# A change to a kernel

A Trainium2 kernel in raw Bass. Each change is traced through the code before it is run; then its result is given, and at the end why.

## The inputs

From the reference program:

~~~python
kernel_name = 'mk_seq_preln_d1_jaxref_r4_5c19c4'
~~~

The reference program's inputs, by name, type and shape:

~~~text
L0_attn_x: float32 [16, 512, 512]
L0_attn_Wq: float32 [256, 512]
L0_attn_Wk: float32 [256, 512]
L0_attn_Wv: float32 [512, 512]
L0_attn_Wog: float32 [512, 512]
L0_attn_Wig: float32 [8, 512]
L0_attn_big: float32 [8]
L0_attn_Wfg: float32 [8, 512]
L0_attn_bfg: float32 [8]
L0_attn_gamma: float32 [8, 64]
L0_attn_Wout: float32 [512, 512]
L0_ffn_w1: float32 [2048, 512]
L0_ffn_b1: float32 [2048]
L0_ffn_w2: float32 [512, 2048]
L0_ffn_b2: float32 [512]
~~~

## The kernel

This version passes the check below. Parts that the changes do not touch are left out, as marked.

~~~python
from contextlib import ExitStack
import concourse.bass as bass
from concourse import mybir
F32 = mybir.dt.float32
F16 = mybir.dt.float16
I32 = mybir.dt.int32
ALU = mybir.AluOpType
ACT = mybir.ActivationFunctionType
AX = mybir.AxisListType
RMAX = bass.bass_isa.ReduceOp.max
RADD = bass.bass_isa.ReduceOp.add
P = 128
# ... lines 13 to 20 left out
def at(b, per, k):
    return b * per + k
# ... lines 23 to 31 left out
def block_program(nc, x, Wq, Wk, Wv, Wog, Wig, big, Wfg, bfg, gamma, Wout, w1, b1, w2, b2, out):
    B, S, D = x.shape
    QK, DV_ALL = Wq.shape[0], Wv.shape[0]
    NH, DHV = gamma.shape
    DQ = QK // NH
    FF = w1.shape[0]
# ... lines 38 to 40 left out
    HG = NH * DQ // P
    H4 = NH // HG
# ... lines 43 to 47 left out
    UNITS = FF * D // (P * D)
# ... lines 49 to 51 left out
    assert (T, KD, HG, QK, DV_ALL) == (4, 4, 2, 256, D)
    HEADS = [g * H4 + h for h in range(H4) for g in range(HG)]
# ... lines 54 to 62 left out
    with ExitStack() as ctx:
# ... lines 64 to 67 left out
        def sem(name):
            return ctx.enter_context(nc.semaphore(name))
# ... lines 70 to 88 left out
        asum = sb("asum", [P, UNITS // 2])
        thr = sb("thr", [P, 4])
# ... lines 91 to 96 left out
        qT = sb("qT", [P, HG, S])
        kT = sb("kT", [P, HG, S])
        qw = sb("qw", [P, HG, LATE])
        fcol = sb("fcol", [P, HG, T - 1])
# ... lines 101 to 104 left out
        cst = sb("cst", [P, T - 1, HG, H4 * VA])
# ... lines 106 to 111 left out
        mean2, dif2, dev2, ve2, rstd2 = (sb(n + "2", [P, T]) for n in ("mean", "dif", "dev", "ve", "rstd"))
        den, hsum, hvar, hinv = (sb(n, [P, NH]) for n in ("den", "hsum", "hvar", "hinv"))
        gu, gl = g32[0:NH, 0, :], g32[0:NH, 1, :]
        gi, gf = kT[0:NH, 0, :], kT[0:NH, 1, :]
        th, ge = qT[0:GROWS, 0, :], qT[0:NH, 1, :]
        cent = [kT[:, i, :] for i in range(2)]
        hog = [qT[:, i, :] for i in range(2)]
        square = ktok[:, 0:2, :]
        kq_parts = (cst[:, :, :, :].rearrange("p a g n -> p (a g n)")[:, 0:HG * S].bitcast(F16)
                    .rearrange("p (a g s) -> p a g s", a=2, g=HG))
        kst = hoT[:, :, :, :].rearrange("p a k s -> p (a k) s")
        def qst(b):
            return xres[:, :, :].bitcast(F16).rearrange("p t (a s) -> p (t a) s", s=S) if isinstance(b, int) and b == 0 \
                else gT[:, HI, NF - NH:NF, :]
        rows = gT[:, :, :, :].bitcast(F32).rearrange("p a n s -> p (a n s)").rearrange("p (n s) -> p n s", s=D)
        pa, pf, ps, ph = pb("pa"), pb("pf"), pb("ps"), pb("ph")
        s_wload = [sem(f"s_wload{g}") for g in range(5)]
        s_small = sem("s_small")
        s_w12 = [[sem(f"s_w{w}load{n}") for n in range(4)] for w in (1, 2)]
        s_const = sem("s_const")
        s_ident = sem("s_ident")
        s_pchain = sem("s_pchain")
        s_dchain = sem("s_dchain")
        s_amax = sem("s_amax")
        s_allmax = sem("s_allmax")
        s_scales = sem("s_scales")
        s_whi = sem("s_whi")
        s_wfill = sem("s_wfill")
        s_wfree = [sem(f"s_wfree{n}") for n in range(4)]
        s_abs = sem("s_abs")
# ... lines 142 to 148 stand in the diff
        r_stored, w_stored = sem("r_stored"), sem("w_stored")
        r_loaded = [sem(f"r_loaded{g}") for g in range(HG)]
        w_loaded = sem("w_loaded")
        out_stored = [sem(f"out_stored{t}") for t in range(T)]
        pa_fill, pf_fill, ps_fill, ph_fill = sem("pa_fill"), sem("pf_fill"), sem("ps_fill"), sem("ph_fill")
        pa_free = [sem("pa_free0"), sem("pa_free1")]
        pf_free = [sem("pf_free0"), sem("pf_free1")]
        ps_free = [sem("ps_free0"), sem("ps_free1")]
        ph_free = sem("ph_free")
        dve_l, dve_a = sem("dve_l"), sem("dve_a")
        pool_a = sem("pool_a")
        var1, var2 = sem("var1"), sem("var2")
        rstd1_ok, rstd2_ok = sem("rstd1_ok"), sem("rstd2_ok")
        xn_ok, xn2_ok = sem("xn_ok"), sem("xn2_ok")
        x_hi, x2_hi = sem("x_hi"), sem("x2_hi")
        gate_dve, gate_act = sem("gate_dve"), sem("gate_act")
        r_ok = sem("r_ok")
        masked = sem("masked")
        d_ok = sem("d_ok")
        qw_ok, fcol_ok = sem("qw_ok"), sem("fcol_ok")
        k_ok, kq_ok = sem("k_ok"), sem("kq_ok")
        c_ok = sem("c_ok")
        sq_ok = sem("sq_ok")
        hvar_ok = sem("hvar_ok")
        hn_ok = sem("hn_ok")
        ho_hi, ho_lo = sem("ho_hi"), sem("ho_lo")
        x1b_ok = sem("x1b_ok")
        g_hi, gs_ok = sem("g_hi"), sem("gs_ok")
        sig_ok = sem("sig_ok")
        def skipped(b, use):
# ... lines 179 to 188 left out
        PF_SETUP = UNITS // 2
# ... lines 190 to 193 left out
        def per_head(ap, n):
            return ap.rearrange("p (a h) -> p a h", h=H4).unsqueeze(3).to_broadcast([P, HG, H4, n])
        def heads(j):
            return ph[:, :, 0:H4 * VA].rearrange("p a (h v) -> p a h v", v=VA)[:, :, :, 0:DHV]
        def by_head(ap):
            return ap.rearrange("p (a h v) -> p a h v", a=HG, h=H4)
# ... lines 200 to 204 left out
        def low(u):
            return x2T[:, LO, u % 4, :]
# ... lines 207 to 210 left out
        def _(sp):
            sp.dma_start(xin[:, :, :], x[0].rearrange("(t p) d -> p t d", p=P)).then_inc(x_loaded, 16)
            for g, parts in enumerate(((Wq, Wk), (Wv,), (Wog,), (Wout,))):
                n = 4 * g
                for w in parts:
                    k = w.shape[0] // P
                    sp.dma_start(rows[:, n:n + k, :], w.rearrange("(n p) d -> p n d", p=P)).then_inc(s_wload[g], 16)
# ... lines 218 to 234 left out
            def gate_rows(b):
                sp.wait_ge(r_ok, at(b, 1, 1))
                sp.dma_start(gate_r[b], th[0:NH, :]).then_inc(r_stored, 16)
                sp.wait_ge(gate_act, at(b, 5, 4))
                sp.dma_start(gate_w[b], ge[:, 0:LATE]).then_inc(w_stored, 16)
                if not (isinstance(b, int) and b == 0):
                    sp.wait_ge(ph_fill, at(b, PH_USES, 0))
                sp.wait_ge(r_stored, at(b, 16, 16))
                for g in range(HG):
# ... lines 244 to 246 left out
                sp.wait_ge(w_stored, at(b, 16, 16))
                for h in range(H4):
                    for g in range(HG):
# ... lines 250 to 261 left out
            for n in range(4):
                sp.wait_ge(s_tern, 4 * (n + 1))
                sp.dma_start(rows[:, 4 * n:4 * n + 4, :],
# ... lines 265 to 273 left out
            store(B - 2)
            store(B - 1)
            for t in range(T):
                sp.wait_ge(out_stored[t], 16 * B)
        @block.gpsimd
        def _(pool):
            nc.gpsimd.memset(gate_bias[:, :], 0.0)
            nc.gpsimd.memset(th, 0.0).then_inc(s_const, 1)
            nc.gpsimd.memset(ident[:, :], 0.0)
            nc.gpsimd.memset(causal[:, :], 0.0)
            nc.gpsimd.memset(own_head[:, :], 1.0)
            nc.gpsimd.memset(one[:, :], 1.0)
            nc.gpsimd.memset(stack[:, :], 0.0)
            nc.gpsimd.memset(amax[:, :], 0.0)
            nc.gpsimd.memset(half[:, :], -0.5)
            nc.gpsimd.memset(vaug[:, :, :, DHV:VA], 1.0).then_inc(s_pchain, 1)
            pool.wait_ge(s_pchain, 1)
            nc.gpsimd.affine_select(out=ident[:, :], in_=ident[:, :], compare_op=ALU.not_equal, fill=1.0,
                                    base=0, pattern=[[-1, P]], channel_multiplier=1)
            nc.gpsimd.affine_select(out=causal[:, :], in_=causal[:, :], compare_op=ALU.is_ge, fill=MASKED,
                                    base=0, pattern=[[1, P]], channel_multiplier=-1)
            nc.gpsimd.affine_select(out=own_head[:, :], in_=own_head[:, :], compare_op=ALU.is_ge, fill=0.0,
                                    base=0, pattern=[[-DQ, H4]], channel_multiplier=1).then_inc(s_pchain, 1)
            pool.wait_ge(s_pchain, 2)
            nc.gpsimd.affine_select(out=own_head[:, :], in_=own_head[:, :], compare_op=ALU.is_ge, fill=0.0,
                                    base=DQ - 1, pattern=[[DQ, H4]], channel_multiplier=-1)
            nc.gpsimd.tensor_copy(ident16[:, :], ident[:, :]).then_inc(s_ident, 1)
            def w_sum(n):
                pool.wait_ge(s_asum, n + 1)
                nc.gpsimd.partition_all_reduce(thr[:, 1:2], thr[:, 0:1], P, RADD).then_inc(s_allsum, 1)
# ... lines 304 to 316 stand in the diff
                        pool.wait_ge(r_loaded[n // 2], at(b, 16, 16))
                    rows_of = dec[:, 2 * n:2 * n + 2, :].rearrange("p h (t s) -> p (h t) s", s=P)
                    nc.gpsimd.tensor_tensor(rows_of, rows_of,
                                            causal[:, :].unsqueeze(1).to_broadcast([P, 2 * T, P]),
                                            ALU.add).then_inc(masked, 1)
            def weigh_queries(b):
                pool.wait_ge(fcol_ok, at(b, 1, 1))
                pool.wait_ge(pa_free[(U_Q + 1) % 2], pa_done(b, U_Q + 1))
                pool.wait_ge(pa_free[U_Q % 2], pa_done(b, U_Q))
                nc.gpsimd.tensor_tensor(qw[:, :, :], qw[:, :, :], qT[:, :, P:S], ALU.mult).then_inc(qw_ok, 1)
            def head_norm(b, j):
                pool.wait_ge(hvar_ok, at(b, T, j + 1))
                nc.gpsimd.tensor_tensor(hinv[:, :], hvar[:, :], half[:, :], ALU.pow).then_inc(pool_a, 1)
                pool.wait_ge(pool_a, at(b, POOL_A, j + 1))
                hc = by_head(cent[j % 2])
                nc.gpsimd.tensor_tensor(hc, hc, per_head(hinv[:, :], DHV), ALU.mult).then_inc(hn_ok, 1)
            def gated_lo(b, j):
                pool.wait_ge(ho_hi, at(b, T, j + 1))
                nc.gpsimd.tensor_tensor(hoT[:, LO, :, tok(j)], hog[j % 2].rearrange("p (k s) -> p k s", s=P),
                                        hoT[:, HI, :, tok(j)], ALU.subtract).then_inc(ho_lo, 1)
            def residual_bias(b, t):
                use = U_Y[t]
                pool.wait_ge(pa_free[use % 2], pa_done(b, use))
                if not (isinstance(b, int) and b == 0):
                    pool.wait_ge(out_stored[t], at(b, 16, 0))
                nc.gpsimd.tensor_tensor(x1b[:, t, :], xres[:, t, :], b2r[:, :], ALU.add).then_inc(x1b_ok, 1)
            def layer_norm2(b):
                pool.wait_ge(var2, at(b, 1, 1))
                nc.gpsimd.tensor_tensor(rstd2[:, :], ve2[:, :], half[:, 0:T], ALU.pow).then_inc(rstd2_ok, 1)
            layer_norm(0)
            pool.wait_ge(s_amax, 1)
            nc.gpsimd.partition_all_reduce(pow2[:, :], amax[:, :], P, RMAX).then_inc(s_allmax, 1)
            def sequence(b, ahead):
                if ahead:
                    layer_norm(b + 1)
                first = isinstance(b, int) and b == 0
# ... lines 353 to 380 stand in the diff
            sequence(0, True)
            with pool.Fori(1, B - 1) as b:
                sequence(b, True)
            sequence(B - 1, False)
        @block.scalar
        def _(act):
            def weights_hi():
                act.wait_ge(s_scales, 1)
                for n in range(W_BANKS):
                    g, k = divmod(n, KD)
                    act.wait_ge(s_wfill, n + 1)
                    if g < 4:
                        nc.scalar.activation(wT[:, HI, k, g * D:(g + 1) * D], wbank[n % 4], ACT.Copy,
                                             scale=wscale[:, g:g + 1]).then_inc(s_whi, 1)
                    else:
                        nc.scalar.activation(wgT[:, HI, :, :], wbank[n % 4][:, 0:KD * GROWS].rearrange("p (k r) -> p k r", r=GROWS),
                                             ACT.Copy, scale=wscale[:, W_GATE:W_GATE + 1]).then_inc(s_whi, 1)
            def load_w1():
                for n in range(4):
                    act.wait_ge(s_wfree[n], W_READ[n])
# ... lines 401 to 408 stand in the diff
                        act.wait_ge(gate_act, 5)
                    else:
                        act.wait_ge(s_abs, UNITS // 2 * w + n)
                    if w == 1 and n == 0:
                        act.wait_ge(s_asum, 1)
                    nc.scalar.activation(g32[:, :, :], rows[:, 2 * n:2 * n + 2, :], ACT.Abs,
                                         accum_out=asum[:, n:n + 1]).then_inc(s_abs, 1)
            def ternary_out(w, pairs):
                for q in pairs:
                    act.wait_ge(s_ufill, UNITS // 2 * w + q + 1)
                    if w == 0:
                        dst = w1T[:, :, 2 * q * P:(2 * q + 2) * P].rearrange("p k (u c) -> p u k c", c=P)
                        src = pair_bank(q)
                    else:
                        dst = w2T[:, 8 * (q % 2):8 * (q % 2) + 8, q // 2 * P:(q // 2 + 1) * P]
                        src = pair_bank(q).rearrange("p u k c -> p (u k) c")
                    nc.scalar.activation(dst, src, ACT.Copy).then_inc(pf_free[q % 2], 1)
            def split_hi(b, ks):
                for k in ks:
                    when, use = x_use(b, k)
                    act.wait_ge(pa_fill, pa_filled(when, use))
                    nc.scalar.activation(xT[:, HI, k, :], pa[:, use % 2, :], ACT.Copy,
                                         scale=X_SCALE).then_inc(x_hi, 1)
            def gates(b):
                act.wait_ge(pa_fill, pa_filled(b, U_GATE))
                nc.scalar.activation(th, pa[0:GROWS, U_GATE % 2, :], ACT.Tanh, bias=gate_bias[:, 0:1],
                                     scale=evac[0:GROWS, W_GATE:W_GATE + 1]).then_inc(pa_free[U_GATE % 2], 1)
                act.wait_ge(gate_dve, at(b, 4, 1))
                nc.scalar.activation(ge, ge, ACT.Exp).then_inc(gate_act, 1)
                value(b, 0)
                act.wait_ge(gate_dve, at(b, 4, 2))
                nc.scalar.activation(gl, gu, ACT.Ln).then_inc(gate_act, 1)
                value(b, 1)
                value(b, 2)
                act.wait_ge(gate_dve, at(b, 4, 3))
                nc.scalar.activation(stack[32:32 + NH, :], gu, ACT.Exp, scale=-1.0).then_inc(gate_act, 1)
                act.wait_ge(gate_dve, at(b, 4, 4))
                nc.scalar.activation(ge[:, 0:LATE], ge[:, 0:LATE], ACT.Exp).then_inc(gate_act, 1)
                nc.scalar.activation(stack[64:64 + NH, 0:LATE], gf[:, 0:LATE], ACT.Exp).then_inc(gate_act, 1)
                value(b, 3)
            def value(b, t):
                use = U_V + t
                act.wait_ge(pa_fill, pa_filled(b, use))
                nc.scalar.activation(vaug[:, t, :, 0:DHV], pa[:, use % 2, :].rearrange("p (h v) -> p h v", v=DHV),
                                     ACT.Copy, scale=evac[:, W_V:W_V + 1]).then_inc(pa_free[use % 2], 1)
            def output_gate(b, *ns):
                for n in ns:
                    use = U_O + n
                    act.wait_ge(pa_fill, pa_filled(b, use))
                    nc.scalar.activation(sigT[:, n, :], pa[:, use % 2, :], ACT.Copy,
                                         scale=evac[:, W_O:W_O + 1]).then_inc(pa_free[use % 2], 1)
            def sigmoids(b):
                for n in (U_O + 2, U_O + 3):
                    act.wait_ge(pa_free[n % 2], pa_done(b, n))
                nc.scalar.activation(sigT[:, :, :], sigT[:, :, :], ACT.Sigmoid).then_inc(sig_ok, 1)
            def gate_columns(b):
# ... lines 465 to 480 stand in the diff
                                         scale=evac[:, W_GELU:W_GELU + 1]).then_inc(pa_free[use % 2], 1)
            def decay(b, first):
                act.wait_ge(masked, at(b, NH // 2, first // 2 + 1))
                if first == 0:
                    act.wait_ge(ph_free, at(b, PH_USES, U_GT + 1))
                for h in (first, first + 1):
                    for j in range(T):
                        last = nc.scalar.activation(dec[:, h, tok(j)], dec[:, h, tok(j)], ACT.Exp,
                                                    bias=gtok[:, j, ROW_C, h:h + 1])
                    last.then_inc(d_ok, 1)
            def split2_hi(fb, ks):
                for k in ks:
                    act.wait_ge(pf_fill, at(fb, PF_USES, U_T2 + k + 1))
                    nc.scalar.activation(x2T[:, HI, k, :], pf[:, (U_T2 + k) % 2, :], ACT.Copy,
                                         scale=X_SCALE).then_inc(x2_hi, 1)
            def gelu(fb, f):
                use = U_F1 + f
                act.wait_ge(pf_fill, at(fb, PF_USES, use + 1))
                if f >= 2:
                    act.wait_ge(gs_ok, at(fb, NF, f - 1))
                if f == 0:
                    act.wait_ge(gate_act, at(fb, 5, 5))
                nc.scalar.activation(g32[:, f % 2, :], pf[:, use % 2, :], ACT.Gelu, bias=b1c[:, f:f + 1],
                                     scale=1.0 / X_SCALE).then_inc(pf_free[use % 2], 1)
                act.wait_ge(pf_free[use % 2], pf_done(fb, use))
                nc.scalar.activation(gT[:, HI, f, :], g32[:, f % 2, :], ACT.Copy,
                                     scale=wscale[:, W_GELU:W_GELU + 1]).then_inc(g_hi, 1)
            def squares(b, j):
                act.wait_ge(ph_free, at(b, PH_USES, U_H + j + 1))
                nc.scalar.activation(square, cent[j % 2].rearrange("p (a s) -> p a s", a=2), ACT.Square).then_inc(sq_ok, 1)
            def gated_hi(b, j):
                use = U_HT[j]
                act.wait_ge(pa_free[use % 2], pa_done(b, use))
                nc.scalar.activation(hoT[:, HI, :, tok(j)], hog[j % 2].rearrange("p (k s) -> p k s", s=P),
# ... lines 515 to 526 stand in the diff
                    if run_f and n >= 2:
                        split2_hi(fb, (2 * n - 4, 2 * n - 3))
                if run_f:
# ... lines 530 to 558 stand in the diff
            sequence(0, None, True)
            with act.Fori(1, B - 1) as b:
                sequence(b, b - 1, True)
            sequence(B - 1, B - 2, False)
            split2_hi(B - 1, range(KD))
            act.wait_ge(gs_ok, at(B - 1, NF, 0))
            for f in range(NF):
                gelu(B - 1, f)
        @block.vector
        def _(dve):
            def largest(g):
                dve.wait_ge(s_wload[g], 32 if g == W_QK else 16)
                if g == W_OUT:
                    dve.wait_ge(s_small, 80)
                    wo = rows[:, 4 * g:4 * g + 4, :]
                    nc.vector.tensor_tensor(wo, wo, g32[:, 0, :].unsqueeze(1).to_broadcast([P, 4, D]),
                                            ALU.mult).then_inc(s_dchain, 1)
                    dve.wait_ge(s_dchain, 1)
                if g == W_QK:
                    dve.wait_ge(s_ident, 1)
                nc.vector.tensor_reduce(amax[:, g:g + 1], rows[:, 4 * g:4 * g + 4, :], AX.XY, ALU.max,
                                        apply_absolute_value=True)
            def scales():
                dve.wait_ge(s_wload[4], 32)
                nc.vector.tensor_reduce(amax[0:GROWS, W_GATE:W_GATE + 1], th, AX.X, ALU.max, apply_absolute_value=True)
                nc.vector.tensor_scalar(gate_bias[:, :], gate_bias[:, :], 1.0 / CAP, None, ALU.mult)
                nc.vector.tensor_reduce(amax[:, W_GELU:W_GELU + 1], b1c[:, :], AX.X, ALU.max,
                                        apply_absolute_value=True).then_inc(s_amax, 1)
                dve.wait_ge(s_allmax, 1)
                nc.vector.tensor_scalar(pow2[:, W_GELU:W_GELU + 1], pow2[:, W_GELU:W_GELU + 1], float(D), None,
                                        ALU.add).then_inc(s_dchain, 1)
# ... lines 590 to 593 left out
                nc.vector.tensor_scalar(pow2[:, :], pow2[:, :], 2.0 ** -100, 1.0 / TOP, ALU.max, ALU.mult).then_inc(s_dchain, 1)
                dve.wait_ge(s_dchain, 4)
                nc.vector.reciprocal(wscale[:, :], pow2[:, :])
                nc.vector.tensor_copy(winv[:, :], pow2[:, :])
                nc.vector.tensor_scalar(split_scale[:, 1:2], pow2[:, W_QK:W_QK + 1], 2.0 ** 9, pow2[:, W_QK:W_QK + 1],
                                        ALU.mult, ALU.mult)
                for g, c in ((W_QK, 1.0 / X_SCALE), (W_V, 1.0 / X_SCALE), (W_O, 1.0 / X_SCALE), (W_OUT, 1.0 / H_SCALE),
                             (W_GATE, 1.0 / (X_SCALE * CAP))):
                    nc.vector.tensor_scalar(evac[:, g:g + 1], pow2[:, g:g + 1], c, None, ALU.mult)
                nc.vector.tensor_scalar(evac[:, W_GELU:W_GELU + 1], pow2[:, W_QK:W_QK + 1], DQ ** -0.5 / X_SCALE, None,
                                        ALU.mult).then_inc(s_scales, 1)
                dve.wait_ge(s_scales, 1)
                nc.vector.tensor_scalar(split_scale[:, 0:1], wscale[:, W_QK:W_QK + 1], 2.0 ** -9, None, ALU.mult)
                nc.vector.tensor_scalar(split_scale[:, 1:2], split_scale[:, 1:2], 2.0 ** 9, None,
                                        ALU.mult).then_inc(s_dchain, 1)
            def weights_lo():
                for n in range(W_BANKS):
                    g, k = divmod(n, KD)
                    dve.wait_ge(s_whi, n + 1)
                    if g < 4:
                        hi, lo = (wT[:, part, k, g * D:(g + 1) * D] for part in (HI, LO))
                        src = wbank[n % 4]
                    else:
                        hi, lo = (wgT[:, part, :, :] for part in (HI, LO))
                        src = wbank[n % 4][:, 0:KD * GROWS].rearrange("p (k r) -> p k r", r=GROWS)
                    nc.vector.scalar_tensor_tensor(lo, src, wscale[:, g:g + 1], hi, ALU.mult,
                                                   ALU.subtract).then_inc(s_wfree[n % 4], 1)
            def threshold(w):
                dve.wait_ge(s_abs, UNITS // 2 * (w + 1))
                nc.vector.tensor_reduce(thr[:, 0:1], asum[:, :], AX.X, ALU.add).then_inc(s_asum, 1)
                dve.wait_ge(s_allsum, w + 1)
                nc.vector.tensor_scalar(thr[:, 2:3], thr[:, 1:2], 1.0 / (FF * D), 0.7, ALU.mult, ALU.mult).then_inc(s_dchain, 1)
                dve.wait_ge(s_dchain, 6 + w)
# ... lines 627 to 633 stand in the diff
                                                   ALU.subtract).then_inc(s_tern, 1)
            def mean_var(st, mean, dif, dev, order, ch):
                nc.vector.tensor_tensor(mean[:, :], st[:, :, 1], st[:, :, 4], ALU.add)
                nc.vector.tensor_tensor(dif[:, :], st[:, :, 1], st[:, :, 4], ALU.subtract)
                nc.vector.tensor_tensor(dev[:, :], st[:, :, 2], st[:, :, 5], ALU.add).then_inc(order, 1)
                dve.wait_ge(order, ch.next())
                nc.vector.tensor_scalar(mean[:, :], mean[:, :], 0.5, None, ALU.mult)
                nc.vector.scalar_tensor_tensor(dif[:, :], dif[:, :], 0.25, dif[:, :], ALU.mult, ALU.mult)
                nc.vector.tensor_scalar(dev[:, :], dev[:, :], 1.0 / D, LN_EPS, ALU.mult, ALU.add).then_inc(order, 1)
                dve.wait_ge(order, ch.next())
            def norm_stats(b):
                ch = Chain(b, DVE_L)
                dve.wait_ge(x_loaded, at(b, 16, 16))
                for t in range(T):
                    last = nc.vector.bn_stats(st1[:, t, :], xin[:, t, :])
                last.then_inc(dve_l, 1)
                dve.wait_ge(dve_l, ch.next())
                mean_var(st1, mean1, dif1, dev1, dve_l, ch)
                nc.vector.tensor_tensor(ve1[:, :], dif1[:, :], dev1[:, :], ALU.add).then_inc(var1, 1)
            def norm_apply(b):
                dve.wait_ge(rstd1_ok, at(b, 1, 1))
                for t in range(T):
                    nc.vector.tensor_scalar(xin[:, t, :], xin[:, t, :], mean1[:, t:t + 1], rstd1[:, t:t + 1],
                                            ALU.subtract, ALU.mult).then_inc(xn_ok, 1)
            def split_lo(b, ks):
                for k in ks:
                    when, use = x_use(b, k)
                    dve.wait_ge(x_hi, at(b, KD, k + 1))
                    nc.vector.scalar_tensor_tensor(xT[:, LO, k, :], pa[:, use % 2, :], X_SCALE, xT[:, HI, k, :],
                                                   ALU.mult, ALU.subtract).then_inc(pa_free[use % 2], 1)
# ... lines 664 to 700 left out
            def split_parts(b, ch, use, whole):
                for n in range(HG):
# ... lines 703 to 713 left out
            def keys(b):
                dve.wait_ge(ph_free, at(b, PH_USES, U_GT + 1))
                for j in range(T - 1):
                    use = U_KTOK + j
                    dve.wait_ge(pa_fill, pa_filled(b, use))
                    nc.vector.tensor_tensor(ktok[:, j, :].rearrange("p (h d) -> p h d", d=DQ),
                                            pa[:, use % 2, 0:QK].rearrange("p (h d) -> p h d", d=DQ),
                                            gtok[:, j, ROW_G, :].unsqueeze(2).to_broadcast([P, NH, DQ]),
                                            ALU.mult).then_inc(pa_free[use % 2], 1)
# ... lines 723 to 725 left out
            def state(b, j):
                dve.wait_ge(ph_fill, at(b, PH_USES, U_U + j + 1))
                nc.vector.tensor_tensor(cst[:, j, :, :].rearrange("p a (h v) -> p a h v", v=VA),
                                        ph[:, :, 0:H4 * VA].rearrange("p a (h v) -> p a h v", v=VA),
                                        own_head[:, :].unsqueeze(1).unsqueeze(3).to_broadcast([P, HG, H4, VA]),
# ... lines 731 to 736 left out
                if j >= 1:
                    for g in range(HG):
# ... lines 739 to 820 left out
            def sequence(b, fb, ahead):
                ca = Chain(b, DVE_A)
                run_f = fb is not None
                gate_decay(b, ca, [lambda: norm2_apply(fb, (0, 1)) if run_f else None,
                                   lambda: norm2_apply(fb, (2, 3)) if run_f else None])
                if ahead:
                    norm_stats(b + 1)
                    norm_apply(b + 1)
                split_parts(b, ca, U_K, kT[:, :, :])
                for h in range(H4):
                    stack_heads(kst, (HI, HI, LO, LO), h, k_ok)
                    if h == 1:
                        keys(b)
                        chunk_decay(b)
                dve.wait_ge(k_ok, at(b, H4, H4))
                split_parts(b, ca, U_Q, qT[:, :, :])
                for h in range(H4):
                    if run_f and h % 2 == 0:
                        split2_lo(fb, (h, h + 1))
                    stack_heads(qst(b), (HI, LO, HI, LO), h, kq_ok)
                dve.wait_ge(kq_ok, at(b, H4, H4))
                if not run_f:
                    threshold(0)
                def hidden(*fs):
                    if run_f:
                        for f in fs:
                            gelu_lo(fb, f)
                hidden(0, 1)
                for n in range(NH):
                    if not run_f:
                        ternary(0, (2 * n, 2 * n + 1))
                    weigh(b, n)
                    hidden(2 + n)
                for j in range(T - 1):
# ... lines 855 to 892 stand in the diff
            norm_apply(0)
            largest(W_QK)
            split_lo(0, range(KD))
            largest(W_V)
            largest(W_O)
            largest(W_OUT)
            scales()
            weights_lo()
            sequence(0, None, True)
            with dve.Fori(1, B - 1) as b:
                sequence(b, b - 1, True)
            sequence(B - 1, B - 2, False)
            norm2_apply(B - 1, range(T))
            split2_lo(B - 1, range(KD))
            for f in range(NF):
                gelu_lo(B - 1, f)
            for t in range(T):
                result(B - 1, t)
        @block.tensor
        def _(pe):
            PARTS = ((HI, HI), (HI, LO), (LO, HI))
            def weights():
                pe.wait_ge(s_ident, 1)
                pe.wait_ge(s_amax, 1)
                for n in range(2):
                    pe.wait_ge(pa_free[n], pa_done(*x_use(0, 2 + n)))
                for n in range(W_BANKS):
                    g, k = divmod(n, KD)
                    bank = wbank[n % 4]
                    if n >= 4:
                        pe.wait_ge(s_wfree[n % 4], n // 4)
                    for i in range(4):
                        if g < 4:
                            last = nc.tensor.transpose(bank[:, tok(i)], rows[:, 4 * g + i, tok(k)], ident[:, :])
# ... lines 927 to 932 left out
            def ternary_transpose(w, pairs):
                for q in pairs:
                    n = UNITS // 2 * w + q
                    pe.wait_ge(s_tern, 2 * n + 2)
                    if n >= 2:
                        pe.wait_ge(pf_free[q % 2], n // 2)
                    for i in range(2):
                        for k in range(KD):
                            last = nc.tensor.transpose(pair_bank(q)[:, i, k, :], tern(2 * q + i)[:, tok(k)], ident16[:, :])
                    last.then_inc(s_ufill, 1)
# ... lines 943 to 984 left out
            def gate_columns(b):
                take_ph(b, U_GT)
                pe.wait_ge(gate_act, at(b, 5, 5))
                for t in range(T):
                    last = nc.tensor.transpose(ph[:, 0, t * P:t * P + STACK], stack[:, tok(t)],
                                               ident[0:STACK, 0:STACK])
                last.then_inc(ph_fill, 1)
            def key_tokens(b):
                for n in range(HG):
                    pe.wait_ge(pa_free[(U_K + n) % 2], pa_done(b, U_K + n))
                for j in range(T - 1):
                    bank = take_pa(b, U_KTOK + j)
                    for g in range(HG):
                        last = nc.tensor.transpose(bank[:, tok(g)], kT[:, g, tok(j)], ident[:, :])
                    last.then_inc(pa_fill, 1)
            def outer(b, j):
# ... lines 1001 to 1005 left out
                for g in range(HG):
# ... lines 1007 to 1009 left out
            def scores(b, n):
                if not (isinstance(b, int) and b == 0 and n < 2):
                    pe.wait_ge(ps_free[n % 2], at(b, NH // 2, n // 2))
                if n % HG == 0:
                    pe.wait_ge(kq_ok, at(b, H4, n // HG + 1))
# ... lines 1015 to 1018 left out
            def chunk(b, j):
# ... lines 1020 to 1028 left out
                for g in range(HG):
# ... lines 1030 to 1073 left out
            FIRST, SECOND, ALL = range(NF // 2), range(NF // 2, NF), range(NF)
            def sequence(b, fb, ahead):
                def hidden(*fs):
                    if fb is not None:
                        for f in fs:
                            up(fb, f)
                def model(t, fs):
                    if fb is not None:
                        down(fb, t, fs)
                gates(b)
                for t in range(T):
                    tokens(b, U_V + t, xT, t, C_V)
                for n in range(HG):
                    features(b, U_K + n, C_QK + QK + n * P)
                gate_columns(b)
                for n in range(HG):
                    features(b, U_Q + n, C_QK + n * P)
                key_tokens(b)
                for n in range(KD):
                    features(b, U_O + n, C_O + n * P)
                    if fb is not None and n >= 2:
                        transposes2(fb, (2 * n - 4, 2 * n - 3))
                outer(b, 0)
                hidden(0, 1)
                for n in range(NH):
                    scores(b, n)
                    if fb is None:
                        ternary_transpose(0, (n,))
                    hidden(2 + n)
                for j in range(1, T - 1):
# ... lines 1104 to 1139 stand in the diff
            sequence(0, None, True)
            with pe.Fori(1, B - 1) as b:
                sequence(b, b - 1, True)
            sequence(B - 1, B - 2, False)
            transposes2(B - 1, range(KD))
            for f in range(NF):
                up(B - 1, f)
            for t in range(T):
                down(B - 1, t, ALL)
_INS = ["x", "Wq", "Wk", "Wv", "Wog", "Wig", "big", "Wfg", "bfg", "gamma", "Wout"]
_FFN = ["w1", "b1", "w2", "b2"]
def kernel(**inputs):
    import numpy as np
    import concourse.bacc as bacc
    from concourse.bass_utils import run_bass_kernel_spmd
    nc = bacc.Bacc("TRN2", target_bir_lowering=False, num_devices=1)
    arrays, args = {}, []
    for name in [f"L0_attn_{n}" for n in _INS] + [f"L0_ffn_{n}" for n in _FFN]:
        a = np.ascontiguousarray(inputs[name])
        arrays[name] = a
        args.append(nc.dram_tensor(name, a.shape, mybir.dt.from_np(a.dtype), kind="ExternalInput").ap())
    shape = inputs["L0_attn_x"].shape
    out = nc.dram_tensor("out", shape, F32, kind="ExternalOutput").ap()
    block_program(nc, *args, out)
    return run_bass_kernel_spmd(nc, [arrays], core_ids=[0]).results[0]["out"]
~~~

## The check

Each version is built for the chip and then run in the instruction-level simulator with its race detector on. The run must end, and the outputs must be finite and agree with the reference within bounds. A version can fail by a data race, a semaphore race, a deadlock, NaN or inf, wrong values, a read of memory that it has not written, or a refusal by the build. The simulator fills memory that was never written with NaN and refuses most reads of bytes that still belong to an earlier tile.

## Change 1, to the kernel above

~~~diff
--- before.py
+++ after.py
@@ -142,7 +142,7 @@
         s_asum = sem("s_asum")
         s_allsum = sem("s_allsum")
         s_thr = sem("s_thr")
-        s_low = sem("s_low")
+        s_low = [sem("s_low_pool"), sem("s_low_dve")]
         s_tern = sem("s_tern")
         s_ufill = sem("s_ufill")
         x_loaded, res_loaded = sem("x_loaded"), sem("res_loaded")
@@ -304,13 +304,13 @@
             def layer_norm(b):
                 pool.wait_ge(var1, at(b, 1, 1))
                 nc.gpsimd.tensor_tensor(rstd1[:, :], ve1[:, :], half[:, 0:T], ALU.pow).then_inc(rstd1_ok, 1)
-            def ternary_low(w, units):
-                for u in units:
+            def ternary_low():
+                for u in range(0, UNITS, 2):
                     if u == 0:
-                        pool.wait_ge(s_thr, w + 1)
-                    if UNITS * w + u >= 4:
-                        pool.wait_ge(s_tern, UNITS * w + u - 3)
-                    nc.gpsimd.tensor_scalar(low(u), rows[:, u, :], thr[:, 3:4], None, ALU.is_le).then_inc(s_low, 1)
+                        pool.wait_ge(s_thr, 1)
+                    if u >= 4:
+                        pool.wait_ge(s_tern, u - 3)
+                    nc.gpsimd.tensor_scalar(low(u), rows[:, u, :], thr[:, 3:4], None, ALU.is_le).then_inc(s_low[0], 1)
             def decay(b):
                 for n in range(NH // 2):
                     if n % 2 == 0:
@@ -353,28 +353,20 @@
                 decay(b)
                 if first:
                     w_sum(0)
-                    ternary_low(0, range(UNITS))
+                    ternary_low()
                 weigh_queries(b)
+                head_norm(b, 0)
                 if first:
                     w_sum(1)
-                head_norm(b, 0)
                 head_norm(b, 1)
                 gated_lo(b, 0)
-                if first:
-                    ternary_low(1, range(0, 4))
                 head_norm(b, 2)
                 gated_lo(b, 1)
-                if first:
-                    ternary_low(1, range(4, 8))
                 head_norm(b, 3)
                 residual_bias(b, 0)
                 gated_lo(b, 2)
-                if first:
-                    ternary_low(1, range(8, 12))
                 residual_bias(b, 1)
                 gated_lo(b, 3)
-                if first:
-                    ternary_low(1, range(12, UNITS))
                 residual_bias(b, 2)
                 residual_bias(b, 3)
                 layer_norm2(b)
@@ -401,8 +393,8 @@
                 for n in range(4):
                     act.dma_start(rows[:, 4 * n:4 * n + 4, :],
                                   w1.rearrange("(n p) d -> p n d", p=P)[:, 4 * n:4 * n + 4, :]).then_inc(s_w12[0][n], 16)
-            def absolute_sums(w):
-                for n in range(UNITS // 2):
+            def absolute_sums(w, *ns):
+                for n in ns:
                     if n % 2 == 0:
                         act.wait_ge(s_w12[w][n // 2], 16)
                     if w == 0 and n == 0:
@@ -465,16 +457,17 @@
                 act.wait_ge(ph_fill, at(b, PH_USES, U_GT + 1))
                 nc.scalar.activation(gtok[:, :, :, :], ph[:, 0, :].rearrange("p (t a h) -> p t a h", t=T, h=32)[:, :, 0:3, 0:NH],
                                      ACT.Copy).then_inc(ph_free, 1)
-            def keys(b):
-                for n in range(HG):
+            def keys(b, *ns):
+                for n in ns:
                     use = U_K + n
                     act.wait_ge(pa_fill, pa_filled(b, use))
                     nc.scalar.activation(kT[:, n, :], pa[:, use % 2, :], ACT.Copy,
                                          scale=evac[:, W_QK:W_QK + 1]).then_inc(pa_free[use % 2], 1)
-            def queries(b):
-                act.wait_ge(r_stored, at(b, 16, 16))
-                act.wait_ge(w_stored, at(b, 16, 16))
-                for n in range(HG):
+            def queries(b, *ns):
+                if 0 in ns:
+                    act.wait_ge(r_stored, at(b, 16, 16))
+                    act.wait_ge(w_stored, at(b, 16, 16))
+                for n in ns:
                     use = U_Q + n
                     act.wait_ge(pa_fill, pa_filled(b, use))
                     nc.scalar.activation(qT[:, n, :], pa[:, use % 2, :], ACT.Copy,
@@ -515,12 +508,22 @@
                                      ACT.Copy).then_inc(ho_hi, 1)
             def sequence(b, fb, ahead):
                 gates(b)
-                keys(b)
-                gate_columns(b)
-                queries(b)
                 run_f = fb is not None
-                if not run_f:
-                    absolute_sums(0)
+                if run_f:
+                    keys(b, 0, 1)
+                    gate_columns(b)
+                    queries(b, 0, 1)
+                else:
+                    absolute_sums(0, 0)
+                    keys(b, 0)
+                    absolute_sums(0, 1, 2)
+                    keys(b, 1)
+                    gate_columns(b)
+                    absolute_sums(0, 3, 4)
+                    queries(b, 0)
+                    absolute_sums(0, 5)
+                    queries(b, 1)
+                    absolute_sums(0, 6, 7)
                 for n in range(KD):
                     decay(b, 2 * n)
                     output_gate(b, n)
@@ -530,29 +533,33 @@
                     for f in range(NF):
                         gelu(fb, f)
                 else:
-                    ternary_out(0, range(8))
-                    absolute_sums(1)
+                    ternary_out(0, range(0, 5))
+                    for n in range(3):
+                        absolute_sums(1, n)
+                        ternary_out(0, (5 + n,))
+                    absolute_sums(1, 3, 4, 5, 6, 7)
+                def ternary2(*pairs):
+                    if not run_f:
+                        ternary_out(1, pairs)
                 sigmoids(b)
                 squares(b, 0)
                 squares(b, 1)
+                ternary2(0)
                 gated_hi(b, 0)
-                if not run_f:
-                    ternary_out(1, (0, 1))
                 squares(b, 2)
+                ternary2(1, 2)
                 gated_hi(b, 1)
                 squares(b, 3)
-                if not run_f:
-                    ternary_out(1, (2, 3))
+                ternary2(3)
                 gated_hi(b, 2)
+                ternary2(4, 5)
                 if ahead:
                     split_hi(b + 1, (0, 1))
-                if not run_f:
-                    ternary_out(1, (4, 5))
                 gated_hi(b, 3)
+                ternary2(6)
                 if ahead:
                     split_hi(b + 1, (2, 3))
-                if not run_f:
-                    ternary_out(1, (6, 7))
+                ternary2(7)
             split_hi(0, range(KD))
             weights_hi()
             load_w1()
@@ -627,7 +634,12 @@
                 nc.vector.tensor_scalar(thr[:, 3:4], thr[:, 2:3], -1.0, None, ALU.mult).then_inc(s_thr, 1)
             def ternary(w, units):
                 for u in units:
-                    dve.wait_ge(s_low, UNITS * w + u + 1)
+                    by_pool = w == 0 and u % 2 == 0
+                    if not by_pool:
+                        if u >= 4 or w > 0:
+                            dve.wait_ge(s_tern, UNITS * w + u - 3)
+                        nc.vector.tensor_scalar(low(u), rows[:, u, :], thr[:, 3:4], None, ALU.is_le).then_inc(s_low[1], 1)
+                    dve.wait_ge(s_low[0 if by_pool else 1], u // 2 + 1 if w == 0 else UNITS // 2 + u + 1)
                     if UNITS * w + u >= 4:
                         dve.wait_ge(s_ufill, (UNITS * w + u) // 2 - 1)
                     nc.vector.scalar_tensor_tensor(tern(u), rows[:, u, :], thr[:, 2:3], low(u), ALU.is_ge,
@@ -855,38 +867,39 @@
                     state(b, j)
                     hidden(NH + 2 + j)
                 hidden(13, 14, 15)
-                if not run_f:
-                    threshold(1)
                 def done(t):
                     if run_f:
                         result(fb, t)
+                def ternary2(*units):
+                    if not run_f:
+                        ternary(1, units)
                 done(0)
                 head_stats(b, 0, ca)
+                if not run_f:
+                    threshold(1)
+                ternary2(0, 1, 2)
                 head_stats(b, 1, ca)
                 gated(b, 0)
+                ternary2(3, 4, 5)
                 done(1)
-                if not run_f:
-                    ternary(1, range(0, 4))
                 head_stats(b, 2, ca)
                 gated(b, 1)
+                ternary2(6, 7, 8)
                 head_stats(b, 3, ca)
                 done(2)
-                if not run_f:
-                    ternary(1, range(4, 8))
                 gated(b, 2)
+                ternary2(9, 10, 11)
                 residual(b, 0, ca)
                 if ahead:
                     split_lo(b + 1, (0, 1))
                 gated(b, 3)
-                if not run_f:
-                    ternary(1, range(8, 12))
+                ternary2(12, 13)
                 residual(b, 1, ca)
                 if ahead:
                     split_lo(b + 1, (2, 3))
+                ternary2(14, 15)
                 residual(b, 2, ca)
                 done(3)
-                if not run_f:
-                    ternary(1, range(12, UNITS))
                 residual(b, 3, ca)
                 assert ca.n == DVE_A, ca.n
             norm_stats(0)
@@ -1104,36 +1117,37 @@
                     hidden(NH + 1 + j)
                     outer(b, j)
                 hidden(12, 13, 14, 15)
+                def ternary2(*pairs):
+                    if fb is None:
+                        ternary_transpose(1, pairs)
                 model(0, ALL)
                 chunk(b, 0)
                 model(1, FIRST)
                 chunk(b, 1)
+                ternary2(0)
                 model(1, SECOND)
                 head_transposes(b, 0)
                 chunk(b, 2)
+                ternary2(1, 2)
                 model(2, FIRST)
                 head_transposes(b, 1)
-                if fb is None:
-                    ternary_transpose(1, (0, 1))
                 chunk(b, 3)
+                ternary2(3)
                 model(2, SECOND)
                 head_transposes(b, 2)
-                if fb is None:
-                    ternary_transpose(1, (2, 3))
                 project(b, 0)
+                ternary2(4, 5)
                 if ahead:
                     transposes(b + 1, (0, 1))
                 model(3, FIRST)
                 head_transposes(b, 3)
                 project(b, 1)
-                if fb is None:
-                    ternary_transpose(1, (4, 5))
+                ternary2(6)
                 if ahead:
                     transposes(b + 1, (2, 3))
                 model(3, SECOND)
                 project(b, 2)
-                if fb is None:
-                    ternary_transpose(1, (6, 7))
+                ternary2(7)
                 project(b, 3)
             transposes(0, range(KD))
             weights()
~~~

### Trace

1. The hunks, in order.
- `s_low` becomes `[s_low_pool, s_low_dve]`.
- Pool `ternary_low()` now does only even units of weight 0, with waits on `s_thr >= 1` and `s_tern >= u - 3`, and increments `s_low[0]`.
- Pool `sequence`: the four `ternary_low(1, ...)` calls go, and `w_sum(1)` moves behind `head_norm(b, 0)`.
- ACT `absolute_sums(w, *ns)`, `keys`, `queries` take index lists. In block 0, weight-0 sums (`g32`, `asum`, `rows`) are interleaved with keys and queries.
- ACT `ternary_out` for both weights is spread more finely (banks `pf`, `pf_free`).
- DVE `ternary` computes `low(u)` itself for odd units of weight 0 and all units of weight 1, reading `thr[:, 3:4]` and incrementing `s_low[1]`.
- DVE `sequence`: `threshold(1)` moves behind `head_stats(b, 0, ca)`, and units are grouped 0-2, 3-5, 6-8, 9-11, 12-13, 14-15.
- PE `ternary_transpose(1, ...)` is spread as pairs 0; 1,2; 3; 4,5; 6; 7.

2. Do the `s_low` counts match? For weight 0, Pool unit 0 makes `s_low[0]` 1, unit 2 makes it 2, unit 14 makes it 8; DVE waits `u // 2 + 1` = 1, 2, 8. For odd units DVE makes `s_low[1]` 1 at u=1 and 8 at u=15, and waits the same. For weight 1 the wait is `UNITS // 2 + u + 1` = 9 at u=0 and 24 at u=15, and the increments reach 9 and 24. Each semaphore has one incrementing engine, so no wait can be met by a foreign increment.

3. Is a `low` slot overwritten while still read? The slot is `x2T[:, LO, u % 4, :]`. At weight 0, u=5, DVE waits `s_tern >= 2`, which is unit 1's finish, the last reader of slot 1. Pool at u=4 waits 1, at u=14 waits 11. At weight 1, u=0, the wait is `16 + 0 - 3` = 13, the finish of unit 12, which used slot 0; at u=15 it is 28, the finish of weight 1's unit 11. Every reuse is ordered by `s_tern`.

4. ACT reordering in block 0. Does `absolute_sums(0, 0)` overwrite `g32` while the gates use it as `gu`/`gl`? Its first call has `act.wait_ge(gate_act, 5)`, and the fifth increment is the `stack[64:64 + NH, ...]` Exp, after the Exp that reads `gu`. The DVE's gate readers are mostly left out; `gate_dve` 4 has been awaited by then, and `gelu` uses the same gate_act 5 before writing `g32`. Nothing printed contradicts it. Later calls wait `s_abs >= UNITS // 2 * w + n`, so writes to `g32` follow each other. `asum` for weight 1 is held by `s_asum >= 1`. `queries(b, 1)` follows `queries(b, 0)`, which holds the `r_stored` and `w_stored` waits.

5. Can ACT stall the weight-1 loads? `absolute_sums(1, 0)` needs `s_w12[1][0]`, sent by SP after `s_tern >= 4`. `absolute_sums(1, 6)` needs `s_tern >= 16`; unit 15 waits `s_ufill >= 6`, and PE pairs 0 to 5 need only `pf_free` from `ternary_out` pairs 0 to 3, which ACT issued already. Even pair 7 needs pair 5 freed, issued before. No cycle.

6. The moved `w_sum(1)`: Pool runs `head_norm(b, 0)`, which waits `hvar_ok` from `head_stats(b, 0, ca)`; DVE issues that before `threshold(1)`, so `s_asum` 2 follows. Pool then gives `s_allsum` 2. No cycle. The earlier Pool readers of `thr[:, 3:4]` are complete, because DVE has waited `s_low[0] >= 8`.

7. The weight-1 pairs. Unit 4 waits `s_ufill >= 9`, PE pair 0, which needs `s_tern >= 18` (units 0 and 1, done) and `pf_free[0] >= 4`. Unit 8 waits 11, pair 2: `s_tern >= 22` (units 4, 5) and `pf_free[0] >= 5`, ACT pair 0 after `squares(b, 1)`. Unit 12 waits 13, pair 4, after `project(b, 0)`. Before it DVE's `split_lo(b + 1, (0, 1))` needs PE `transposes` behind `ternary2(4, 5)`; pair 5 wants `s_tern >= 28`, unit 11, which DVE issues earlier than `residual(b, 0, ca)`. Unit 14 waits 14, pair 5; pair 6 wants 30, unit 13, issued before the second `split_lo`. Pair 7 wants 32. The order closes, apart from helper bodies left out.

8. Who orders DVE's new reads of `thr[:, 3:4]`? Its writer is the last line of `threshold`: `nc.vector.tensor_scalar(thr[:, 3:4], thr[:, 2:3], -1.0, None, ALU.mult).then_inc(s_thr, 1)`. The next line is `def ternary(w, units)`, so `threshold` ends without a wait on `s_thr`.
For weight 0 the first unit is Pool's: Pool waits `s_thr >= 1`, then increments `s_low[0]`, and DVE waits `s_low[0] >= 1` before u=1 issues its own compare. That path covers weight 0.
For weight 1, `by_pool` is False at u=0. DVE issues `threshold(1)` and then `ternary2(0, 1, 2)` with nothing between. The only wait is `dve.wait_ge(s_tern, 13)`, met long ago, since `s_tern` was already 16 for `absolute_sums(1, 6)`. Next comes `nc.vector.tensor_scalar(low(u), rows[:, u, :], thr[:, 3:4], None, ALU.is_le)`.
That reads, as a pointer scalar, the column the immediately preceding DVE instruction writes.

9. Does DVE queue order make that safe? The Trainium skill's page "VectorE: DVE Perf Modes" says it does not: the pipeline flush between Vector instructions is no visibility fence, and a [P,1] result used as the next instruction's scalar was measured stale without a semaphore. The kernel itself treats the sibling column that way: `dve.wait_ge(s_dchain, 6 + w)` stands between writing `thr[:, 2:3]` and reading it. Nothing anywhere now waits `s_thr >= 2`; the removed `pool.wait_ge(s_thr, w + 1)` with the `s_low` wait was the path that did so for weight 1. The following `s_low[1] >= 9` wait comes after the read, too late.

10. Remaining access: operands of the new compare are SBUF on both sides with a [P,1] scalar, as Pool had; `rows` for weight 1 is landed before `s_abs` 16, awaited in `threshold(1)`. Legal and ordered.

11. Weighing: counts, slots and cross-engine cycles close. The unordered write and read of `thr[:, 3:4]` in `threshold(1)` followed by unit 0 of `ternary(1, ...)` occurs on every schedule, since both are adjacent on DVE. A stale value would be the weight-0 threshold, possibly giving wrong ternary weights, but the race detector should meet the access pair first. The forecast is a data race.

Verdict before the run: it fails with a data race (chance of passing: 6 in 100).

### Result

The version failed with a data race.

~~~text
RaceCondition: Single-core race (core 0)
READ(thr) without proper synchronization with prior op WRITE(thr) which is DVE instruction #184, but this READ is only synchronized with DVE instructions through #183.
Prior Instruction I-1678 : DVE TensorScalarPtr wait:S[s_dchain]>=7 out=[dt.float32@thr_set+3:[[4, 128], [1, 1]]] in=[dt.float32@thr_set+2:[[4, 128], [1, 1]], -1] op0=AluOpType.mult reverse0=False op1=AluOpType.bypass reverse1=False apply_transpose=False is_tensor_scalar_addr=False is_scalar_tensor_tensor=False is_tensor_tensor_scan=False negate_second_output=False  update:S[s_thr]++1
Current Instruction I-1680 : DVE TensorScalarPtr wait:S[s_tern]>=13 out=[dt.float16@x2T_set+2048:[[4096, 128], [1, 512]]] in=[dt.float32@gT_set:[[8192, 128], [1, 512]], dt.float32@thr_set+3:[[4, 128], [1, 1]]] op0=AluOpType.is_le reverse0=False op1=AluOpType.bypass reverse1=False apply_transpose=False is_tensor_scalar_addr=False is_scalar_tensor_tensor=False is_tensor_tensor_scan=False negate_second_output=False  update:S[s_low_dve]++1
~~~

## Trying a fix

Step 8 already found this. DVE instruction #184 is I-1678, the write of `thr[:, 3:4]` at `s_dchain >= 7`, so weight 1; I-1680, with `s_tern >= 13`, is unit 0's compare, synchronized only through #183. A wait on `s_thr` closing `threshold` covers both weights.

~~~diff
--- before.py
+++ after.py
@@ -633,4 +633,5 @@
                 dve.wait_ge(s_dchain, 6 + w)
                 nc.vector.tensor_scalar(thr[:, 3:4], thr[:, 2:3], -1.0, None, ALU.mult).then_inc(s_thr, 1)
+                dve.wait_ge(s_thr, w + 1)
             def ternary(w, units):
                 for u in units:
~~~

`s_thr` is raised once per `threshold` call, so `w + 1` counts exactly the write just issued, and every later DVE compare is ordered behind it. The increment is DVE's own and already in its queue, so the wait cannot deadlock. Pool's `s_thr >= 1` is unaffected. The remaining risk is a second fault that this race hid in the regrouped weight-1 units, though the printed waits of pairs 0 to 7 close without a cycle. Chance of passing: 88 in 100.

The patched version passed the check.

The run confirms that the wait removes the reported race and that no second fault showed in the regrouped units; the patched version was not run on a chip. It cures the fault and keeps the whole change. For weight 0 the wait gives up no overlap, since unit 0's `s_low[0]` wait already follows Pool's wait on `s_thr`. A wait on `s_thr >= 2` before unit 0's weight-1 compare would also mend it.

## Why change 1 failed

The rule is the one on the Trainium skill's VectorE page: queue order and the pipeline flush do not make a same-engine read-after-write safe. Before the change the compare ran on Pool behind `pool.wait_ge(s_thr, w + 1)`, which ordered it for both weights. The page's stale [P,1] scalar was measured on trn2, so a chip is exposed to harm too; this kernel's result on a chip is not known.

The trace in hindsight. Steps 8 and 9 decided it, and the message confirms them. Step 4 leaned partly on left-out DVE gate lines, and step 7 on left-out helper bodies. The patched version keeps those reorderings and adds only the wait, so the check found no fault there. The stale value suggested in step 11 was not observed in any run.

To carry over. When a computation moves from one engine onto the Vector engine that produces one of its operands, check that a wait or an explicit drain still orders the read after the write, for example a wait on the producer's own semaphore or one through another engine, as Pool's `s_low[0]` does for weight 0, because Vector queue order does not cover a read-after-write.
